# A change to a kernel

A Trainium2 kernel in raw Bass. Each change is traced through the code before it is run; then its result is given, and at the end why.

## The inputs

From the reference program:

~~~python
kernel_name = 'mk_adj_resnorm_d2_adj_r2_c1d30c'
~~~

The reference program's inputs, by name, type and shape:

~~~text
x: float32 [64, 128, 256]
adj: float32 [64, 128, 128]
nodemask: float32 [64, 128]
L0_gnn_Wqk: float32 [256, 512]
L0_gnn_Wv: float32 [256, 256]
L1_gnn_Wq_w: float32 [256, 256]
L1_gnn_Wq_b: float32 [256]
L1_gnn_Wk_w: float32 [256, 256]
L1_gnn_Wk_b: float32 [256]
L1_gnn_Wv_w: float32 [256, 256]
L1_gnn_Wv_b: float32 [256]
~~~

## The kernel

This version passes the check below. Lines that stand in the diff are not repeated here, as marked.

~~~python
from contextlib import ExitStack
import concourse.bass as bass
from concourse import mybir
F32 = mybir.dt.float32
F32R = mybir.dt.float32r
ALU = mybir.AluOpType
ACT = mybir.ActivationFunctionType
AX = mybir.AxisListType
GRAPHS, NODES, DIM = 64, 128, 256
HALVES = DIM // 128
PAIRS = GRAPHS // 2
PAIR_X = 2 * DIM
PAIR_N = 2 * NODES
ADJ_COLS = PAIR_N + 2
VAL_COLS = DIM + 2
EPS = 1e-5
# ... lines 17 to 24 stand in the diff
    ctx = ExitStack()
    with ctx:
        def sb(name, shape, dt=F32):
            return ctx.enter_context(nc.sbuf_tensor(name, shape, dt))
        def sem(name):
            return ctx.enter_context(nc.semaphore(name))
        def sems(name, n):
            return [sem(f"{name}{i}") for i in range(n)]
        p0 = sb("p0", [128, P0_COLS])
        p1 = sb("p1", [128, P1_COLS])
        wqkT = p0[:, 0:4 * DIM].rearrange("p (t a) -> p t a", t=4)
        wv0 = p0[:, 4 * DIM:P0_COLS].rearrange("p (t a) -> p t a", t=HALVES)
        wq1, wk1, wv1T = (p1[:, n * 2 * DIM:(n + 1) * 2 * DIM].rearrange("p (t a) -> p t a", t=HALVES)
                          for n in range(3))
        bq = p1[:, 6 * DIM:6 * DIM + 2]
        bk = p1[:, 6 * DIM + 2:6 * DIM + 4]
        bq_wide = sb("bq_wide", [128, HALVES, 128])
        bv_all = sb("bv_all", [128, DIM])
        ident = sb("ident", [128, 128])
        minus_half = sb("minus_half", [128, 4])
        w0_hi = sb("w0_hi", [128, HALVES, 2 * DIM], F32R)
        w0_lo = sb("w0_lo", [128, HALVES, 2 * DIM], F32R)
        at_hi = sb("at_hi", [128, HALVES, DIM], F32R)
        at_lo = sb("at_lo", [128, HALVES, DIM], F32R)
        wv1_hi = sb("wv1_hi", [128, HALVES, VAL_COLS], F32R)
        wv1_lo = sb("wv1_lo", [128, HALVES, VAL_COLS], F32R)
        z_bias = sb("z_bias", [128, HALVES])
        s_bias = sb("s_bias", [128, 1])
        x_raw = [sb(f"x_raw{i}", [128, PAIR_X]) for i in range(4)]
        adjt = [sb(f"adjt{i}", [128, ADJ_COLS]) for i in range(4)]
        xt_raw = [sb(f"xt_raw{i}", [128, PAIR_X]) for i in range(2)]
        xt_hi = [sb(f"xt_hi{i}", [128, HALVES, 2, 128], F32R) for i in range(2)]
        xt_lo = [sb(f"xt_lo{i}", [128, HALVES, 2, 128], F32R) for i in range(2)]
        x_hi = [sb(f"x_hi{i}", [128, PAIR_X], F32R) for i in range(2)]
        x_lo = [sb(f"x_lo{i}", [128, PAIR_X], F32R) for i in range(2)]
        adjm = sb("adjm", [128, PAIR_N])
        adjm_hi = [sb(f"adjm_hi{i}", [128, PAIR_N], F32R) for i in range(2)]
        adjm_lo = [sb(f"adjm_lo{i}", [128, PAIR_N], F32R) for i in range(2)]
        agg = sb("agg", [128, 2, DIM])
        w_col = sb("w_col", [128, 2])
        neg_max = sb("neg_max", [2, 1])
        exp_sum = sb("exp_sum", [2, 1])
        exp_row = sb("exp_row", [2, 128])
        inv_sum = sb("inv_sum", [2, 1])
        inv_diag = sb("inv_diag", [2, 2])
        p_col = sb("p_col", [128, 2])
        x1_sum = [sb(f"x1_sum{i}", [128, PAIR_X]) for i in range(2)]
        x1 = [sb(f"x1_{i}", [128, PAIR_X]) for i in range(2)]
        x1b = [sb(f"x1b{i}", [128, PAIR_X]) for i in range(2)]
        x1t = sb("x1t", [128, HALVES, 2, 128])
        x1t_hi = sb("x1t_hi", [128, HALVES, 2, 128], F32R)
        x1t_lo = sb("x1t_lo", [128, HALVES, 2, 128], F32R)
        z = sb("z", [128, HALVES, PAIR_N])
        val = sb("val", [128, 2, VAL_COLS])
        score_bias = sb("score_bias", [128, 2])
        exp_s = sb("exp_s", [128, PAIR_N])
        edge = sb("edge", [128, PAIR_N])
        den_inv = sb("den_inv", [128, 2])
        x2 = [sb(f"x2_{i}", [128, PAIR_X]) for i in range(4)]
        stats1 = sb("stats1", [128, 2, 6])
        stats2 = sb("stats2", [128, 2, 6])
        mean_var = sb("mean_var", [128, 4, 2])
        var_eps = sb("var_eps", [128, 4])
        rstd = sb("rstd", [128, 4])
        shift = sb("shift", [128, 4])
        ps = ctx.enter_context(nc.psum_tensor("ps", [128, 8, 512], F32))
        x1t_ps = ps[:, 0, :].rearrange("p (t g n) -> p t g n", t=HALVES, g=2)
        z_ps = ps[:, 0, :].rearrange("p (t n) -> p t n", t=HALVES)
        sum_ps = ps[:, 1:3, :]
        score_ps = ps[:, 1:3, 384:512]
        val_ps = ps[:, 3:5, :]
        y_ps = ps[:, 5:7, 0:DIM]
        agg_ps = ps[:, 5:7, DIM:2 * DIM]
# ... lines 98 to 113 stand in the diff
        xt_hi_done, x_hi_done, adjm_hi_done = sem("xt_hi_done"), sem("x_hi_done"), sem("adjm_hi_done")
        agg_copied = sems("agg_copied", 2)
        x1t_copied, row_exp_done, z_copied = sem("x1t_copied"), sem("row_exp_done"), sem("z_copied")
        val_copied, score_exp_done, x1_done, out_done = sem("val_copied"), sem("score_exp_done"), sem("x1_done"), sem("out_done")
        w_done = sems("w_done", 2)
        row_max_done, inv_sum_done, inv_diag_done, p_copied = sem("row_max_done"), sem("inv_sum_done"), sem("inv_diag_done"), sem("p_copied")
        x1_sum_done, stats1_done, x1t_hi_done, x1t_lo_done = sem("x1_sum_done"), sem("stats1_done"), sem("x1t_hi_done"), sem("x1t_lo_done")
        score_bias_done, edge_done, den_inv_done = sem("score_bias_done"), sem("edge_done"), sem("den_inv_done")
        x2_done, stats2_done = sem("x2_done"), sem("stats2_done")
        norms_ready = sem("norms_ready")
        mean_var_done, var_eps_done, shift_done = sem("mean_var_done"), sem("var_eps_done"), sem("shift_done")
        xt_lo_done, x_lo_done, adjm_done, adjm_lo_done = sem("xt_lo_done"), sem("x_lo_done"), sem("adjm_done"), sem("adjm_lo_done")
        x1b_done, rstd_done = sem("x1b_done"), sem("rstd_done")
        def graph(g, width=DIM):
            return slice(g * width, (g + 1) * width)
        def transfers4(u, r):
            return 4 * (u - r % 4) + 16
        def transfers2(u, r):
            return 8 * (u - r % 2) + 16
        def norms(t):
            return t + 2
        def slots(eng, slot):
            for t in range(FIRST, LOOP_FROM):
                slot(t, t)
            with eng.Fori(LOOP_FROM, LOOP_TO - UNROLL + 1, UNROLL) as base:
                for j in range(UNROLL):
                    slot(base + j, LOOP_FROM + j)
            for t in range(LOOP_TO, LAST + 1):
                slot(t, t)
        block = ctx.enter_context(nc.Block())
        @block.sync
        def _(sp):
            def load_x(u, r):
                sp.dma_start(x_raw[r % 4][:, :], x_pairs[u]).then_inc(x_loaded[r % 4], 16)
            def load_xt(u, r):
                sp.dma_start(xt_raw[r % 2][:, :], xt_pairs[u]).then_inc(xt_loaded[r % 2], 16)
            def load_adj(u, r):
                sp.dma_start(adjt[r % 4][:, :], adjt_pairs[u]).then_inc(adj_loaded[r % 4], 16)
            def slot(t, r):
                if exists(t + 3) and exists(t - 1):
                    sp.wait_ge(edge_done, t)
                    load_adj(t + 3, r + 3)
                if exists(t + 4) and exists(t + 2):
                    sp.wait_ge(xt_lo_done, t + 3)
                    load_xt(t + 4, r + 4)
                if exists(t + 4) and exists(t):
                    sp.wait_ge(x1_sum_done, t + 1)
                    load_x(t + 4, r + 4)
# ... lines 162 to 171 stand in the diff
                    sp.dma_start(bv_all[:, :], value_bias.partition_broadcast(128)).then_inc(bv_loaded, 16)
            for u in range(2, 4):
                load_adj(u, u)
                load_x(u, u)
            for q in out_stored:
                sp.sem_inc(q, 16)
            slots(sp, slot)
            for q in out_stored:
# ... lines 180 to 185 stand in the diff
                    nc.gpsimd.tensor_tensor(
                        xt_lo[(r + 3) % 2][:, :, :, :].rearrange("p t g n -> p (t g n)"), xt_raw[(r + 3) % 2][:, :],
# ... lines 188 to 202 stand in the diff
                        pool.wait_ge(x1_done, t + 1)
# ... lines 204 to 216 stand in the diff
                        pool.wait_ge(bv_loaded, 16)
                    nc.gpsimd.tensor_tensor(
                        x1b[r % 2][:, :].rearrange("p (g d) -> p g d", g=2),
                        x1[r % 2][:, :].rearrange("p (g d) -> p g d", g=2),
                        bv_all[:, :].unsqueeze(1).broadcast_to([128, 2, DIM]), ALU.add).then_inc(x1b_done, 1)
            nc.gpsimd.memset(ident[:, :], 0.0).then_inc(ident_zeroed, 1)
            nc.gpsimd.memset(minus_half[:, :], -0.5)
            nc.gpsimd.memset(wv1_hi[:, :, DIM:VAL_COLS].bitcast(F32), 0.0)
            nc.gpsimd.memset(wv1_lo[:, :, DIM:VAL_COLS].bitcast(F32), 0.0)
            nc.gpsimd.memset(val[:, :, DIM:DIM + 1], 1.0)
            nc.gpsimd.memset(val[:, :, DIM + 1:VAL_COLS], 0.0).then_inc(consts_ready, 1)
            pool.wait_ge(ident_zeroed, 1)
# ... lines 229 to 234 stand in the diff
            def copy_agg(u, g):
                act.wait_ge(y_done[g], u + 1)
# ... lines 237 to 248 stand in the diff
                    act.wait_ge(score_bias_done, t)
                    if exists(t - 2):
                        act.wait_ge(edge_done, t - 1)
                    for g in range(2):
                        last = nc.scalar.activation(exp_s[:, graph(g, NODES)], score_ps[:, g, :], ACT.Exp,
                                                    bias=score_bias[:, g:g + 1])
                    last.then_inc(score_exp_done, 1)
                if exists(t):
# ... lines 257 to 308 stand in the diff
            def weight(u, r, g):
                dve.wait_ge(agg_copied[g], u + 1)
                if exists(u - 1):
                    dve.wait_ge(w_row_done, u)
# ... lines 313 to 318 stand in the diff
                    if exists(t - 1):
                        dve.wait_ge(x1_done, t)
                    dve.wait_ge(p_copied, t + 2)
                    for g in range(2):
                        last = nc.vector.scalar_tensor_tensor(
                            out=x1_sum[(r + 1) % 2][:, graph(g)], in0=v0_ps[:, g, :], scalar=p_col[:, g:g + 1],
                            in1=x_raw[(r + 1) % 4][:, graph(g)], op0=ALU.mult, op1=ALU.add)
                    last.then_inc(x1_sum_done, 1)
                if exists(t - 1):
                    dve.wait_ge(score_exp_done, t)
                    if exists(t - 2):
                        dve.wait_ge(sum_done, t - 1)
                    nc.vector.tensor_tensor(edge[:, :], exp_s[:, :], adjt[(r - 1) % 4][:, 0:PAIR_N], ALU.mult)\
                        .then_inc(edge_done, 1)
                if exists(t):
                    dve.wait_ge(x1t_copied, t + 1)
                    nc.vector.tensor_copy(x1t_hi[:, :, :, :], x1t[:, :, :, :]).then_inc(x1t_hi_done, 1)
                if exists(t):
                    dve.wait_ge(x1t_hi_done, t + 1)
                    nc.vector.tensor_tensor(x1t_lo[:, :, :, :], x1t[:, :, :, :], x1t_hi[:, :, :, :].bitcast(F32),
                                            ALU.subtract).then_inc(x1t_lo_done, 1)
                if exists(t + 1):
                    dve.wait_ge(x1_sum_done, t + 2)
                    for g in range(2):
                        last = nc.vector.bn_stats(stats1[:, g, :], x1_sum[(r + 1) % 2][:, graph(g)])
                    last.then_inc(stats1_done, 1)
                if exists(t + 1) or exists(t - 2):
                    dve.wait_ge(norms_ready, 1)
                    if exists(t):
                        dve.wait_ge(shift_done, norms(t) - 1)
                    if exists(t + 1):
                        dve.wait_ge(stats1_done, t + 2)
                    if exists(t - 2):
                        dve.wait_ge(stats2_done, t - 1)
                    for g in range(2):
                        if exists(t + 1):
                            last = nc.vector.bn_aggr(mean_var[:, g, :], stats1[:, g, :])
                        if exists(t - 2):
                            last = nc.vector.bn_aggr(mean_var[:, 2 + g, :], stats2[:, g, :])
                    last.then_inc(mean_var_done, 1)
                    dve.wait_ge(mean_var_done, norms(t))
                    nc.vector.tensor_scalar(var_eps[:, :], mean_var[:, :, 1], EPS, None, ALU.add).then_inc(var_eps_done, 1)
# ... lines 361 to 366 stand in the diff
                    dve.wait_ge(x1b_done, t)
                    dve.wait_ge(out_stored[(r - 1) % 4], transfers4(t - 1, r - 1))
                    dve.wait_ge(den_inv_done, t)
                    for g in range(2):
                        last = nc.vector.scalar_tensor_tensor(
                            out=x2[(r - 1) % 4][:, graph(g)], in0=sum_ps[:, g, 0:DIM], scalar=den_inv[:, g:g + 1],
                            in1=x1b[(r - 1) % 2][:, graph(g)], op0=ALU.mult, op1=ALU.add)
                    last.then_inc(x2_done, 1)
                if exists(t + 1) or exists(t - 2):
                    dve.wait_ge(rstd_done, norms(t))
                    nc.vector.scalar_tensor_tensor(out=shift[:, :], in0=mean_var[:, :, 0], scalar=-1.0, in1=rstd[:, :],
                                                   op0=ALU.mult, op1=ALU.mult).then_inc(shift_done, 1)
                if exists(t + 2):
                    dve.wait_ge(w_row_done, t + 3)
                    nc.vector.tensor_reduce(neg_max[:, :], w_row_ps, AX.X, ALU.max, negate=True).then_inc(row_max_done, 1)
                if exists(t + 2):
                    dve.wait_ge(row_exp_done, t + 3)
                    nc.vector.reciprocal(inv_sum[:, :], exp_sum[:, :]).then_inc(inv_sum_done, 1)
# ... lines 385 to 390 stand in the diff
                        last = nc.vector.bn_stats(stats2[:, g, :], x2[(r - 1) % 4][:, graph(g)])
                    last.then_inc(stats2_done, 1)
                if exists(t + 2):
                    dve.wait_ge(p_col_done, t + 3)
                    if exists(t + 1):
                        dve.wait_ge(x1_sum_done, t + 2)
                    nc.vector.tensor_copy(p_col[:, :], p_col_ps).then_inc(p_copied, 1)
                if exists(t):
                    dve.wait_ge(val_copied, t + 1)
# ... lines 400 to 420 stand in the diff
        def _(pe):
            def split_product(out, parts):
                for n, (s_hi, s_lo, m_hi, m_lo) in enumerate(parts):
                    nc.tensor.matmul(out, s_hi, m_hi, start=(n == 0), stop=False)
                    nc.tensor.matmul(out, s_hi, m_lo, start=False, stop=False)
                    mm = nc.tensor.matmul(out, s_lo, m_hi, start=False, stop=(n == len(parts) - 1))
                return mm
            def layer0(u, r, g):
                pe.wait_ge(adjm_lo_done, u + 1)
# ... lines 430 to 441 stand in the diff
                    if exists(t - 1):
                        pe.wait_ge(z_copied, t)
                    for g in range(2):
                        for k in range(HALVES):
                            c = g * DIM + k * 128
                            mm = nc.tensor.transpose(x1t_ps[:, k, g, :], x1[r % 2][:, c:c + 128], ident[:, :])
                    mm.then_inc(x1t_done, 1)
# ... lines 449 to 454 stand in the diff
                    for g in range(2):
                        mm = nc.tensor.matmul(sum_ps[:, g, 0:VAL_COLS], edge[:, graph(g, NODES)], val[:, g, :],
                                              start=True, stop=True)
# ... lines 458 to 463 stand in the diff
                            at_hi[:, k, c], at_lo[:, k, c], x1t_hi[:, k, :, :].rearrange("p g n -> p (g n)"),
                            x1t_lo[:, k, :, :].rearrange("p g n -> p (g n)")) for k in range(HALVES)])
                    mm.then_inc(z_done, 1)
                    for g in range(2):
                        mm = split_product(val_ps[:, g, 0:VAL_COLS], [(
                            x1t_hi[:, k, g, :], x1t_lo[:, k, g, :], wv1_hi[:, k, :], wv1_lo[:, k, :])
                            for k in range(HALVES)])
                    mm.then_inc(val_done, 1)
                if exists(t + 2):
# ... lines 473 to 478 stand in the diff
                        mm = split_product(v0_ps[:, g, :], [(
                            xt_hi[r % 2][:, k, g, :], xt_lo[r % 2][:, k, g, :],
                            w0_hi[:, k, DIM:2 * DIM], w0_lo[:, k, DIM:2 * DIM]) for k in range(HALVES)])
                    mm.then_inc(v0_done, 1)
                for g in range(2):
                    if exists(t):
                        if g == 0:
                            pe.wait_ge(z_copied, t + 1)
                            if exists(t - 1):
                                pe.wait_ge(x2_done, t)
                        for k in range(HALVES):
                            mm = nc.tensor.matmul(score_ps[:, g, :], z[:, k, graph(g, NODES)], x1t[:, k, g, :],
                                                  start=(k == 0), stop=(k == HALVES - 1))
                        if g == 1:
                            mm.then_inc(score_done, 1)
                    if g == 0 and exists(t + 2):
# ... lines 495 to 524 stand in the diff
    import concourse.bacc as bacc
    from concourse.bass_utils import run_bass_kernel_spmd
    a = {name: np.asarray(value) for name, value in inputs.items()}
    def rows(w):
        return w.reshape(-1, 128, w.shape[-1]).transpose(1, 0, 2).reshape(128, -1)
    x = a["x"].reshape(PAIRS, 2, NODES, HALVES, 128)
    adjt = a["adj"].reshape(PAIRS, 2, NODES, NODES).transpose(0, 3, 1, 2).reshape(PAIRS, NODES, PAIR_N)
    mask = a["nodemask"].reshape(PAIRS, 2, NODES).transpose(0, 2, 1)
    arrays = {
        "x_pairs": x.transpose(0, 2, 1, 3, 4).reshape(PAIRS, NODES, PAIR_X),
        "xt_pairs": x.transpose(0, 4, 3, 1, 2).reshape(PAIRS, 128, PAIR_X),
        "adjt_pairs": np.concatenate([adjt, mask], axis=2),
        "params0": np.concatenate([rows(a["L0_gnn_Wqk"].T), rows(a["L0_gnn_Wv"])], axis=1),
        "params1": np.concatenate([rows(a["L1_gnn_Wq_w"]), rows(a["L1_gnn_Wk_w"]), rows(a["L1_gnn_Wv_w"].T),
                                   rows(a["L1_gnn_Wq_b"][:, None]), rows(a["L1_gnn_Wk_b"][:, None])], axis=1),
        "value_bias": a["L1_gnn_Wv_b"],
    }
    arrays = {name: np.ascontiguousarray(value) for name, value in arrays.items()}
    nc = bacc.Bacc("TRN2", target_bir_lowering=False, num_devices=1)
    args = [nc.dram_tensor(name, value.shape, F32, kind="ExternalInput").ap() for name, value in arrays.items()]
    out = nc.dram_tensor("out_pairs", (PAIRS, NODES, PAIR_X), F32, kind="ExternalOutput").ap()
    build(nc, *args, out)
    result = run_bass_kernel_spmd(nc, [arrays], core_ids=[0]).results[0]["out_pairs"]
    return result.reshape(PAIRS, NODES, 2, DIM).transpose(0, 2, 1, 3).reshape(GRAPHS, NODES, DIM)
~~~

## The check

Each version is built for the chip and then run in the instruction-level simulator with its race detector on. The run must end, and the outputs must be finite and agree with the reference within bounds. A version can fail by a data race, a semaphore race, a deadlock, NaN or inf, wrong values, a read of memory that it has not written, or a refusal by the build. The simulator fills memory that was never written with NaN and refuses most reads of bytes that still belong to an earlier tile. The race detector takes semaphore waits and drains, with what follows from them, as order. Queue order serves between TensorE's matmuls and transposes, except in the row-tile case below; on another engine it does not order a compute instruction's write after an earlier compute instruction's read, whatever the distance. It also counts as data races, when nothing orders them, two engines on one PSUM bank and 32-partition quadrant, reads included; two matmuls from different row tiles of one tiling mode into one bank and quadrant; and two Pool instructions in which different Q7 cores both read or both write the same 16 partitions, the cores being counted from each operand's start partition. A wait on an engine's compute instruction covers its earlier compute instructions. Most reads of SBUF or PSUM bytes last written under another tensor's name are refused, padding included.

## Change 1, to the kernel above

~~~diff
--- before.py
+++ after.py
@@ -17,8 +17,9 @@
 ATT_SCALE = 1.0 / 16.0
 P0_COLS = 4 * DIM + HALVES * DIM
 P1_COLS = 3 * HALVES * DIM + 2 * HALVES
+WARM_UP = 12
 LOOP_FROM, LOOP_TO, UNROLL = 4, 28, 4
-FIRST, LAST = -3, PAIRS + 2
+FIRST, LAST = -2, PAIRS + 2
 def exists(pair):
     return not isinstance(pair, int) or 0 <= pair < PAIRS
 def build(nc, x_pairs, xt_pairs, adjt_pairs, params0, params1, value_bias, out_pairs):
@@ -98,16 +99,17 @@
         w_row_ps = ps[0:2, 5, 0:NODES]
         p_col_ps = ps[:, 6, 0:2]
         v0_ps = ps[:, 7, :].rearrange("p (g d) -> p g d", g=2)
-        m0_ps = ps[:, 5, :].rearrange("p (t a) -> p t a", t=HALVES)
-        at_ps = ps[:, 6, :].rearrange("p (t a) -> p t a", t=HALVES)
-        bias_ps = ps[:, 7, :]
-        params0_loaded, params1_loaded, bv_loaded = sem("params0_loaded"), sem("params1_loaded"), sem("bv_loaded")
+        m0_ps = ps[:, 7, :].rearrange("p (t a) -> p t a", t=HALVES)
+        at_ps = ps[:, 3, :].rearrange("p (t a) -> p t a", t=HALVES)
+        bias_ps = ps[:, 4, :]
+        wqk_loaded, wv0_loaded, params1_loaded, bv_loaded = sem("wqk_loaded"), sem("wv0_loaded"), sem("params1_loaded"), sem("bv_loaded")
         x_loaded, adj_loaded, xt_loaded = sems("x_loaded", 4), sems("adj_loaded", 4), sems("xt_loaded", 2)
         out_stored = sems("out_stored", 4)
         ident_zeroed, ident_ready, consts_ready = sem("ident_zeroed"), sem("ident_ready"), sem("consts_ready")
         bq_widened = sem("bq_widened")
         m0_done, at_done, bias_done = sem("m0_done"), sem("at_done"), sem("bias_done")
-        w0_hi_done, w0_lo_done, w1_hi_done, w1_lo_done = sem("w0_hi_done"), sem("w0_lo_done"), sem("w1_hi_done"), sem("w1_lo_done")
+        m0_hi_done, m0_lo_done, wv0_hi_done, wv0_lo_done = sem("m0_hi_done"), sem("m0_lo_done"), sem("wv0_hi_done"), sem("wv0_lo_done")
+        wv1_hi_done, at_hi_done, bias_hi_done, w1_lo_done = sem("wv1_hi_done"), sem("at_hi_done"), sem("bias_hi_done"), sem("w1_lo_done")
         y_done = sems("y_done", 2)
         x1t_done, w_row_done, p_col_done, v0_done = sem("x1t_done"), sem("w_row_done"), sem("p_col_done"), sem("v0_done")
         sum_done, z_done, val_done, score_done = sem("sum_done"), sem("z_done"), sem("val_done"), sem("score_done")
@@ -162,10 +164,12 @@
                 if exists(t - 3):
                     sp.wait_ge(out_done, t - 2)
                     sp.dma_start(out_pairs[t - 3], x2[(r - 3) % 4][:, :]).then_inc(out_stored[(r - 3) % 4], 16)
-            sp.dma_start(p0[:, :], params0).then_inc(params0_loaded, 16)
+            sp.dma_start(p0[:, 0:4 * DIM], params0[:, 0:4 * DIM]).then_inc(wqk_loaded, 16)
             for u in range(2):
                 load_adj(u, u)
                 load_xt(u, u)
+                if u == 0:
+                    sp.dma_start(p0[:, 4 * DIM:P0_COLS], params0[:, 4 * DIM:P0_COLS]).then_inc(wv0_loaded, 16)
                 load_x(u, u)
                 if u == 0:
                     sp.dma_start(p1[:, :], params1).then_inc(params1_loaded, 16)
@@ -180,6 +184,20 @@
                 sp.wait_ge(q, 16 + 16 * PAIRS // 4)
         @block.gpsimd
         def _(pool):
+            def mask_adj(u, r):
+                pool.wait_ge(adj_loaded[r % 4], transfers4(u, r))
+                if exists(u - 1):
+                    pool.wait_ge(adjm_lo_done, u)
+                a = adjt[r % 4]
+                nc.gpsimd.tensor_tensor(
+                    adjm[:, :].rearrange("p (g n) -> p g n", g=2),
+                    a[:, 0:PAIR_N].rearrange("p (g n) -> p g n", g=2),
+                    a[:, PAIR_N:ADJ_COLS].unsqueeze(2).broadcast_to([128, 2, NODES]), ALU.mult)\
+                    .then_inc(adjm_done, 1)
+            def split_adjm(u, r):
+                pool.wait_ge(adjm_hi_done, u + 1)
+                nc.gpsimd.tensor_tensor(adjm_lo[r % 2][:, :], adjm[:, :],
+                                        adjm_hi[r % 2][:, :].bitcast(F32), ALU.subtract).then_inc(adjm_lo_done, 1)
             def slot(t, r):
                 if exists(t + 3):
                     pool.wait_ge(xt_hi_done, t + 4)
@@ -188,15 +206,7 @@
                         xt_hi[(r + 3) % 2][:, :, :, :].rearrange("p t g n -> p (t g n)").bitcast(F32), ALU.subtract)\
                         .then_inc(xt_lo_done, 1)
                 if exists(t + 3):
-                    pool.wait_ge(adj_loaded[(r + 3) % 4], transfers4(t + 3, r + 3))
-                    if exists(t + 2):
-                        pool.wait_ge(adjm_lo_done, t + 3)
-                    a = adjt[(r + 3) % 4]
-                    nc.gpsimd.tensor_tensor(
-                        adjm[:, :].rearrange("p (g n) -> p g n", g=2),
-                        a[:, 0:PAIR_N].rearrange("p (g n) -> p g n", g=2),
-                        a[:, PAIR_N:ADJ_COLS].unsqueeze(2).broadcast_to([128, 2, NODES]), ALU.mult)\
-                        .then_inc(adjm_done, 1)
+                    mask_adj(t + 3, r + 3)
                 if exists(t + 1) or exists(t - 2):
                     pool.wait_ge(var_eps_done, norms(t))
                     if exists(t):
@@ -204,13 +214,12 @@
                     if exists(t - 3):
                         pool.wait_ge(out_done, t - 2)
                     nc.gpsimd.tensor_tensor(rstd[:, :], var_eps[:, :], minus_half[:, :], ALU.pow).then_inc(rstd_done, 1)
-                if exists(t + 3):
+                if exists(t + 3) and r + 3 >= 2:
                     pool.wait_ge(x_hi_done, t + 4)
                     nc.gpsimd.tensor_tensor(x_lo[(r + 3) % 2][:, :], x_raw[(r + 3) % 4][:, :],
                                             x_hi[(r + 3) % 2][:, :].bitcast(F32), ALU.subtract).then_inc(x_lo_done, 1)
-                    pool.wait_ge(adjm_hi_done, t + 4)
-                    nc.gpsimd.tensor_tensor(adjm_lo[(r + 3) % 2][:, :], adjm[:, :],
-                                            adjm_hi[(r + 3) % 2][:, :].bitcast(F32), ALU.subtract).then_inc(adjm_lo_done, 1)
+                if exists(t + 3):
+                    split_adjm(t + 3, r + 3)
                 if exists(t):
                     pool.wait_ge(x1_done, t + 1)
                     if isinstance(t, int) and t == 0:
@@ -229,6 +238,8 @@
             nc.gpsimd.affine_select(out=ident[:, :], in_=ident[:, :], compare_op=ALU.not_equal, fill=1.0, base=0,
                                     pattern=[[-1, 128]], channel_multiplier=1).then_inc(ident_ready, 1)
             pool.wait_ge(consts_ready, 1)
+            mask_adj(0, 0)
+            split_adjm(0, 0)
             slots(pool, slot)
         @block.scalar
         def _(act):
@@ -237,12 +248,30 @@
                 if exists(u - 1):
                     act.wait_ge(w_done[g], u)
                 nc.scalar.copy(agg[:, g, :], agg_ps[:, g, :]).then_inc(agg_copied[g], 1)
+            def split_xt(u, r):
+                act.wait_ge(xt_loaded[r % 2], transfers2(u, r))
+                if exists(u - 2):
+                    act.wait_ge(v0_done, u - 1)
+                nc.scalar.copy(xt_hi[r % 2][:, :, :, :].rearrange("p t g n -> p (t g n)"),
+                               xt_raw[r % 2][:, :]).then_inc(xt_hi_done, 1)
+            def split_x(u, r):
+                act.wait_ge(x_loaded[r % 4], transfers4(u, r))
+                nc.scalar.copy(x_hi[r % 2][:, :], x_raw[r % 4][:, :]).then_inc(x_hi_done, 1)
+            def split_adjm(u, r):
+                act.wait_ge(adjm_done, u + 1)
+                nc.scalar.copy(adjm_hi[r % 2][:, :], adjm[:, :]).then_inc(adjm_hi_done, 1)
             def norm(out, in_, first, done):
                 for g in range(2):
                     n = first + g
                     last = nc.scalar.activation(out[:, graph(g)], in_[:, graph(g)], ACT.Identity,
                                                 bias=shift[:, n:n + 1], scale=rstd[:, n:n + 1])
                 last.then_inc(done, 1)
+            def norm1(u, r):
+                if exists(u):
+                    act.wait_ge(shift_done, norms(u - 1))
+                    if exists(u - 2):
+                        act.wait_ge(x1b_done, u - 1)
+                    norm(x1[r % 2], x1_sum[r % 2], 0, x1_done)
             def slot(t, r):
                 if exists(t - 1):
                     act.wait_ge(score_done, t)
@@ -257,52 +286,52 @@
                     act.wait_ge(x1t_done, t + 1)
                     nc.scalar.copy(x1t[:, :, :, :], x1t_ps).then_inc(x1t_copied, 1)
                 if exists(t + 3):
-                    act.wait_ge(xt_loaded[(r + 3) % 2], transfers2(t + 3, r + 3))
-                    if exists(t + 1):
-                        act.wait_ge(v0_done, t + 2)
-                    nc.scalar.copy(xt_hi[(r + 3) % 2][:, :, :, :].rearrange("p t g n -> p (t g n)"),
-                                   xt_raw[(r + 3) % 2][:, :]).then_inc(xt_hi_done, 1)
+                    split_xt(t + 3, r + 3)
                 if exists(t + 2):
                     copy_agg(t + 2, 0)
                 if exists(t + 3):
-                    act.wait_ge(x_loaded[(r + 3) % 4], transfers4(t + 3, r + 3))
-                    nc.scalar.copy(x_hi[(r + 3) % 2][:, :], x_raw[(r + 3) % 4][:, :]).then_inc(x_hi_done, 1)
+                    split_x(t + 3, r + 3)
                 if exists(t + 2):
                     copy_agg(t + 2, 1)
                 if exists(t - 3):
                     act.wait_ge(shift_done, norms(t) - 1)
                     norm(x2[(r - 3) % 4], x2[(r - 3) % 4], 2, out_done)
                 if exists(t + 3):
-                    act.wait_ge(adjm_done, t + 4)
-                    nc.scalar.copy(adjm_hi[(r + 3) % 2][:, :], adjm[:, :]).then_inc(adjm_hi_done, 1)
+                    split_adjm(t + 3, r + 3)
+                if r == -2:
+                    act.wait_ge(params1_loaded, 16)
+                    act.wait_ge(consts_ready, 1)
+                    nc.scalar.copy(wv1_hi[:, :, 0:DIM], wv1T).then_inc(wv1_hi_done, 1)
                 if exists(t):
                     act.wait_ge(z_done, t + 1)
                     for m in range(HALVES):
                         last = nc.scalar.activation(z[:, m, :], z_ps[:, m, :], ACT.Identity, bias=z_bias[:, m:m + 1])
                     last.then_inc(z_copied, 1)
+                if r < 0:
+                    norm1(t + 1, r + 1)
                 if exists(t + 2):
                     act.wait_ge(row_max_done, t + 3)
                     nc.scalar.activation(exp_row[:, :], w_row_ps, ACT.Exp, bias=neg_max[:, 0:1],
                                          accum_out=exp_sum[:, 0:1]).then_inc(row_exp_done, 1)
-                if exists(t + 1):
-                    act.wait_ge(shift_done, norms(t))
-                    if exists(t - 1):
-                        act.wait_ge(x1b_done, t)
-                    norm(x1[(r + 1) % 2], x1_sum[(r + 1) % 2], 0, x1_done)
+                if r == -2:
+                    act.wait_ge(at_done, 1)
+                    nc.scalar.copy(at_hi[:, :, :], at_ps).then_inc(at_hi_done, 1)
+                if r == -1:
+                    act.wait_ge(bias_done, 1)
+                    nc.scalar.copy(wv1_hi[:, :, DIM], bias_ps[:, 2:4]).then_inc(bias_hi_done, 1)
+                    act.wait_ge(w1_lo_done, 1)
+                if r >= 0:
+                    norm1(t + 1, r + 1)
                 if exists(t):
                     act.wait_ge(val_done, t + 1)
                     nc.scalar.copy(val[:, :, 0:DIM], val_ps[:, :, 0:DIM]).then_inc(val_copied, 1)
-            act.wait_ge(params0_loaded, 16)
-            nc.scalar.copy(w0_hi[:, :, DIM:2 * DIM], wv0)
+            split_adjm(0, 0)
+            split_xt(0, 0)
             act.wait_ge(m0_done, 1)
-            nc.scalar.activation(w0_hi[:, :, 0:DIM], m0_ps, ACT.Copy, scale=ATT_SCALE).then_inc(w0_hi_done, 1)
-            act.wait_ge(params1_loaded, 16)
-            act.wait_ge(consts_ready, 1)
-            nc.scalar.copy(wv1_hi[:, :, 0:DIM], wv1T)
-            act.wait_ge(at_done, 1)
-            nc.scalar.copy(at_hi[:, :, :], at_ps)
-            act.wait_ge(bias_done, 1)
-            nc.scalar.copy(wv1_hi[:, :, DIM], bias_ps[:, 2:4]).then_inc(w1_hi_done, 1)
+            nc.scalar.activation(w0_hi[:, :, 0:DIM], m0_ps, ACT.Copy, scale=ATT_SCALE).then_inc(m0_hi_done, 1)
+            split_x(0, 0)
+            act.wait_ge(wv0_loaded, 16)
+            nc.scalar.copy(w0_hi[:, :, DIM:2 * DIM], wv0).then_inc(wv0_hi_done, 1)
             slots(act, slot)
         @block.vector
         def _(dve):
@@ -313,6 +342,10 @@
                 nc.vector.tensor_tensor_reduce(agg[:, g, :], y_ps[:, g, :], agg[:, g, :],
                                                adjt[r % 4][:, PAIR_N + g:PAIR_N + g + 1], 0.0, ALU.mult, ALU.add,
                                                w_col[:, g:g + 1]).then_inc(w_done[g], 1)
+            def split_x(u, r):
+                dve.wait_ge(x_hi_done, u + 1)
+                nc.vector.tensor_tensor(x_lo[r % 2][:, :], x_raw[r % 4][:, :], x_hi[r % 2][:, :].bitcast(F32),
+                                        ALU.subtract).then_inc(x_lo_done, 1)
             def slot(t, r):
                 if exists(t + 1):
                     dve.wait_ge(v0_done, t + 2)
@@ -361,6 +394,8 @@
                 if exists(t + 2):
                     for g in range(2):
                         weight(t + 2, r + 2, g)
+                if r == -2:
+                    split_x(1, 1)
                 if exists(t - 1):
                     dve.wait_ge(sum_done, t)
                     nc.vector.reciprocal(den_inv[:, :], sum_ps[:, :, DIM]).then_inc(den_inv_done, 1)
@@ -385,6 +420,17 @@
                     dve.wait_ge(inv_sum_done, t + 3)
                     nc.vector.tensor_scalar(inv_diag[:, :], ident[0:2, 0:2], inv_sum[:, 0:1], None, ALU.mult)\
                         .then_inc(inv_diag_done, 1)
+                if r == -2:
+                    dve.wait_ge(wv1_hi_done, 1)
+                    nc.vector.tensor_tensor(wv1_lo[:, :, 0:DIM], wv1T, wv1_hi[:, :, 0:DIM].bitcast(F32), ALU.subtract)
+                    dve.wait_ge(at_hi_done, 1)
+                    nc.vector.tensor_tensor(at_lo[:, :, :], at_ps, at_hi[:, :, :].bitcast(F32), ALU.subtract)
+                if r == -1:
+                    dve.wait_ge(bias_hi_done, 1)
+                    nc.vector.tensor_tensor(wv1_lo[:, :, DIM], bias_ps[:, 2:4], wv1_hi[:, :, DIM].bitcast(F32), ALU.subtract)
+                    nc.vector.tensor_copy(z_bias[:, :], bias_ps[:, 0:2])
+                    nc.vector.tensor_copy(s_bias[:, :], bias_ps[:, 4:5]).then_inc(w1_lo_done, 1)
+                    dve.wait_ge(w1_lo_done, 1)
                 if exists(t - 1):
                     dve.wait_ge(x2_done, t)
                     for g in range(2):
@@ -400,21 +446,21 @@
                     nc.vector.tensor_scalar(score_bias[:, :], val_ps[:, :, DIM], s_bias[:, 0:1], None, ALU.add)\
                         .then_inc(score_bias_done, 1)
             nc.vector.memset(mean_var[:, :, :], 1.0).then_inc(norms_ready, 1)
-            dve.wait_ge(w0_hi_done, 1)
-            nc.vector.tensor_tensor(w0_lo[:, :, DIM:2 * DIM], wv0, w0_hi[:, :, DIM:2 * DIM].bitcast(F32), ALU.subtract)
+            dve.wait_ge(xt_hi_done, 1)
+            nc.vector.tensor_tensor(xt_lo[0][:, :, :, :].rearrange("p t g n -> p (t g n)"), xt_raw[0][:, :],
+                                    xt_hi[0][:, :, :, :].rearrange("p t g n -> p (t g n)").bitcast(F32), ALU.subtract)\
+                .then_inc(xt_lo_done, 1)
+            dve.wait_ge(m0_hi_done, 1)
             nc.vector.scalar_tensor_tensor(
                 out=w0_lo[:, :, 0:DIM], in0=m0_ps, scalar=ATT_SCALE,
-                in1=w0_hi[:, :, 0:DIM].bitcast(F32), op0=ALU.mult, op1=ALU.subtract).then_inc(w0_lo_done, 1)
+                in1=w0_hi[:, :, 0:DIM].bitcast(F32), op0=ALU.mult, op1=ALU.subtract).then_inc(m0_lo_done, 1)
+            split_x(0, 0)
+            dve.wait_ge(wv0_hi_done, 1)
+            nc.vector.tensor_tensor(w0_lo[:, :, DIM:2 * DIM], wv0, w0_hi[:, :, DIM:2 * DIM].bitcast(F32), ALU.subtract)\
+                .then_inc(wv0_lo_done, 1)
             dve.wait_ge(params1_loaded, 16)
             nc.vector.tensor_copy(bq_wide[:, :, :], bq.unsqueeze(2).broadcast_to([128, HALVES, 128])).then_inc(bq_widened, 1)
-            dve.wait_ge(w1_hi_done, 1)
             dve.wait_ge(norms_ready, 1)
-            nc.vector.tensor_tensor(wv1_lo[:, :, 0:DIM], wv1T, wv1_hi[:, :, 0:DIM].bitcast(F32), ALU.subtract)
-            nc.vector.tensor_tensor(at_lo[:, :, :], at_ps, at_hi[:, :, :].bitcast(F32), ALU.subtract)
-            nc.vector.tensor_tensor(wv1_lo[:, :, DIM], bias_ps[:, 2:4], wv1_hi[:, :, DIM].bitcast(F32), ALU.subtract)
-            nc.vector.tensor_copy(z_bias[:, :], bias_ps[:, 0:2])
-            nc.vector.tensor_copy(s_bias[:, :], bias_ps[:, 4:5]).then_inc(w1_lo_done, 1)
-            dve.wait_ge(w1_lo_done, 1)
             dve.wait_ge(ident_ready, 1)
             slots(dve, slot)
         @block.tensor
@@ -430,12 +476,34 @@
                 if exists(u - 1):
                     pe.wait_ge(w_done[g], u)
                     pe.wait_ge(p_copied, u)
+                if r < 2:
+                    pe.wait_ge(xt_lo_done, u + 1)
+                    pe.wait_ge(x_lo_done, u + 1)
                 n = graph(g, NODES)
                 split_product(agg_ps[:, g, :], [(adjm_hi[r % 2][:, n], adjm_lo[r % 2][:, n],
                                                  x_hi[r % 2][:, graph(g)], x_lo[r % 2][:, graph(g)])])
+                if r == 0:
+                    pe.wait_ge(m0_lo_done, 1)
                 split_product(y_ps[:, g, :], [(xt_hi[r % 2][:, k, g, :], xt_lo[r % 2][:, k, g, :],
                                                w0_hi[:, k, 0:DIM], w0_lo[:, k, 0:DIM]) for k in range(HALVES)])\
                     .then_inc(y_done[g], 1)
+            def fold_scores():
+                pe.wait_ge(params1_loaded, 16)
+                for m in range(HALVES):
+                    for k in range(HALVES):
+                        mm = nc.tensor.matmul(at_ps[:, m, :], wk1[:, k, m * 128:(m + 1) * 128], wq1[:, k, :],
+                                              start=(k == 0), stop=(k == HALVES - 1))
+                mm.then_inc(at_done, 1)
+            def fold_biases():
+                for n, (w, b) in enumerate(((wq1, bk), (wk1, bq))):
+                    for m in range(HALVES):
+                        for k in range(HALVES):
+                            nc.tensor.matmul(bias_ps[:, 2 * n + m:2 * n + m + 1], w[:, k, m * 128:(m + 1) * 128],
+                                             b[:, k:k + 1], start=(k == 0), stop=(k == HALVES - 1))
+                pe.wait_ge(bq_widened, 1)
+                for k in range(HALVES):
+                    mm = nc.tensor.matmul(bias_ps[:, 4:5], bq_wide[:, k, :], bk[:, k:k + 1], start=(k == 0), stop=(k == HALVES - 1))
+                mm.then_inc(bias_done, 1)
             def slot(t, r):
                 if exists(t):
                     pe.wait_ge(x1_done, t + 1)
@@ -449,6 +517,10 @@
                 if exists(t + 2):
                     for g in range(2):
                         layer0(t + 2, r + 2, g)
+                if r == -2:
+                    fold_scores()
+                if r == -1:
+                    fold_biases()
                 if exists(t - 1):
                     pe.wait_ge(edge_done, t)
                     pe.wait_ge(val_copied, t)
@@ -458,6 +530,8 @@
                     mm.then_inc(sum_done, 1)
                 if exists(t):
                     pe.wait_ge(x1t_lo_done, t + 1)
+                    if r == 0:
+                        pe.wait_ge(w1_lo_done, 1)
                     for m in range(HALVES):
                         c = slice(m * 128, (m + 1) * 128)
                         mm = split_product(z_ps[:, m, :], [(
@@ -473,6 +547,8 @@
                     for g in range(2):
                         pe.wait_ge(w_done[g], t + 3)
                     nc.tensor.transpose(w_row_ps, w_col[:, :], ident[:, :]).then_inc(w_row_done, 1)
+                    if r + 2 == 0:
+                        pe.wait_ge(wv0_lo_done, 1)
                     if exists(t + 1):
                         pe.wait_ge(x1_sum_done, t + 2)
                     for g in range(2):
@@ -495,30 +571,15 @@
                         pe.wait_ge(inv_diag_done, t + 3)
                         nc.tensor.matmul(p_col_ps, exp_row[:, :], inv_diag[:, :], start=True, stop=True)\
                             .then_inc(p_col_done, 1)
-            pe.wait_ge(params0_loaded, 16)
+            pe.wait_ge(ident_ready, 1)
+            for _ in range(WARM_UP):
+                nc.tensor.matmul(ps[:, 0, 0:128], ident[:, :], ident[:, :], start=True, stop=True)
+            pe.wait_ge(wqk_loaded, 16)
             for m in range(HALVES):
                 for k in range(HALVES):
                     mm = nc.tensor.matmul(m0_ps[:, m, :], wqkT[:, k, m * 128:(m + 1) * 128], wqkT[:, 2 + k, :],
                                           start=(k == 0), stop=(k == HALVES - 1))
             mm.then_inc(m0_done, 1)
-            pe.wait_ge(params1_loaded, 16)
-            for m in range(HALVES):
-                for k in range(HALVES):
-                    mm = nc.tensor.matmul(at_ps[:, m, :], wk1[:, k, m * 128:(m + 1) * 128], wq1[:, k, :],
-                                          start=(k == 0), stop=(k == HALVES - 1))
-            mm.then_inc(at_done, 1)
-            for n, (w, b) in enumerate(((wq1, bk), (wk1, bq))):
-                for m in range(HALVES):
-                    for k in range(HALVES):
-                        nc.tensor.matmul(bias_ps[:, 2 * n + m:2 * n + m + 1], w[:, k, m * 128:(m + 1) * 128],
-                                         b[:, k:k + 1], start=(k == 0), stop=(k == HALVES - 1))
-            pe.wait_ge(bq_widened, 1)
-            for k in range(HALVES):
-                mm = nc.tensor.matmul(bias_ps[:, 4:5], bq_wide[:, k, :], bk[:, k:k + 1], start=(k == 0), stop=(k == HALVES - 1))
-            mm.then_inc(bias_done, 1)
-            pe.wait_ge(w0_lo_done, 1)
-            pe.wait_ge(w1_lo_done, 1)
-            pe.wait_ge(ident_ready, 1)
             slots(pe, slot)
 def kernel(**inputs):
     import numpy as np
~~~

### Trace

1. The diff, hunk by hunk.
- Constants: `WARM_UP = 12`; `FIRST` goes from -3 to -2.
- PSUM: `m0_ps` moves to bank 7, `at_ps` to bank 3, `bias_ps` to bank 4. `params0_loaded` splits into `wqk_loaded` and `wv0_loaded`, and the weight semaphores are split finer.
- Sync: `p0` arrives in two DMAs.
- Pool: helpers `mask_adj` and `split_adjm`; pair 0 runs before the slots; `x_lo` only for pairs 2 and up.
- Scalar: helpers; pair 0's splits in the prologue; weight copies in slots -2 and -1; `norm1` earlier when r < 0.
- Vector: `xt_lo` of pair 0 and `x_lo` of pairs 0 and 1 move here, with `xt_lo_done` and `x_lo_done`; layer-1 weight splits go to slots -2 and -1.
- Tensor: new waits in `layer0`; `fold_scores` in slot -2; `fold_biases` in slot -1; waits on `w1_lo_done` and `wv0_lo_done`; 12 warm-up matmuls into bank 0.

2. Does dropping slot -3 lose work or shift a count? Slot -3 held only `exists(t + 3)` work for pair 0. Its xt_hi, x_hi, adjm_hi, adjm, adjm_lo, xt_lo and x_lo steps all reappear in prologues. `norms(-1)` is 1, and the first bn_aggr is at t=-1, so those counts hold. In the Fori loop r is 4 to 7, so no `r == -2`, `r == -1` or `r < 0` branch is emitted there. No count is lost.

3. Bank 7. PE writes m0; ACT reads after `m0_done`; DVE reads after `m0_hi_done`. PE next writes bank 7 with v0 of pair 0, after `pe.wait_ge(wv0_lo_done, 1)`. That DVE instruction follows the m0_lo one, so both readers are finished. y of pair 0 reads w0_hi and w0_lo after `m0_lo_done`. Closed.

4. Banks 3 and 4. `fold_scores` writes bank 3, ACT copies at_hi after `at_done`, and DVE forms at_lo after `at_hi_done`. The bias bank follows `bias_done`, then `bias_hi_done`. The first val product, at t=0, comes after `pe.wait_ge(w1_lo_done, 1)`, which follows all of these readers on DVE. Bias groups in bank 4 run one after another, so a start flag that clears bits leaves finished sums as data, as the Trainium skill's page "PSUM — Partial Sum Buffer" states. The warm-up in bank 0 reads ident after `ident_ready`, and the next writer there is PE itself. Closed.

5. Is there a deadlock in slot -2? ACT: split_xt(1), copy_agg(0,0), split_x(1), copy_agg(0,1), adjm_hi(1), wv1_hi, exp_row, at_hi. DVE: weights of pair 0, split_x(1), row max, reciprocal, inv_diag, then waits for `wv1_hi_done` and `at_hi_done`. PE: layer0(0), fold_scores, then w_row. at_hi needs `at_done`, which PE gives before w_row; exp_row needs the row max, which DVE gives before its wait for at_hi. No cycle.

6. Slot -1. ACT copies agg of pair 1, then `norm1(0)` waits shift_done >= 1. DVE needs `weight(1, ...)` first, which those copies feed, and rstd from Pool, whose waits are met by ACT's xt_hi(2) and var_eps. exp_row precedes the bias copy; DVE's reciprocal precedes its wait for `bias_hi_done`; PE's fold_biases needs only `bq_widened` from the prologue. No cycle.

7. `x_lo_done` now has two producers: DVE for pairs 0 and 1, Pool from pair 2. Can Pool's increment meet the PE wait of 1 or 2? Pool for pair 2 waits `x_hi_done >= 3`. ACT issues that copy after copy_agg(1,0), which waits `y_done[0] >= 2`. PE gives that after `pe.wait_ge(x_lo_done, u + 1)` with u=1. So both DVE increments precede Pool's first one. The repeated wait of 2 for g=1 was already satisfied. Closed. The same chain covers the overwrites of x_hi[0] and x_lo[0].

8. `xt_lo_done` also has two producers. DVE's prologue:
`dve.wait_ge(xt_hi_done, 1)`, subtract from `xt_raw[0]`, `.then_inc(xt_lo_done, 1)`.
Pool in slot -2 does pair 1: `pool.wait_ge(xt_hi_done, t + 4)`, which is 2, then `.then_inc(xt_lo_done, 1)`.
Is DVE's increment ordered before Pool's? Pool earlier waits for `adj_loaded[0]`, `adjm_hi_done` and its own semaphores. The second xt_hi increment comes from ACT's split_xt(1,1), which waits `xt_loaded[1] >= 16`; `exists(-1)` is false, so there is no v0 wait.
ACT's earlier waits are adjm_done (Pool), xt_loaded[0] (DMA), m0_done (PE), x_loaded[0] and wv0_loaded (DMA). PE reaches m0_done after ident_ready and wqk_loaded alone. No link in that chain waits on DVE. The two increments are unordered.

9. Which waits can take the wrong one? SP in slot t=-2 has exists(2) and exists(0) true: `sp.wait_ge(xt_lo_done, t + 3)` is a wait for 1, and then `load_xt(2, 2)` writes xt_raw[0]. Pool's pair-1 increment alone brings the semaphore to 1. DVE's subtract still reads `xt_raw[0]` at that point on a schedule where DVE lags. SP has no earlier wait that covers DVE: the preceding `edge_done` branch needs exists(-3), false, and the prologue of SP has no DVE wait in the printed lines. So one wait can be met by either of two unordered increments, and the load behind it depends on which.

10. PE's `pe.wait_ge(xt_lo_done, u + 1)` with u=0 has the same ambiguity. There the data is covered by `x_lo_done >= 1`, since DVE does split_x(0) after xt_lo(0). The semaphore ambiguity stays. Could PE's wait come before Pool's increment in any enforced order? Pool's pair-1 step needs only ACT's prologue, not layer0(0), so no.

11. On a usual schedule DVE finishes early: ACT does the m0 copy, split_x(0) and the wv0 copy before xt_hi(1). The values would then be right, so the fault is one of ordering rather than of numbers. With the unmet order, the load into xt_raw[0] against DVE's read is a data race that follows from the same semaphore.

12. Remaining places. z_bias and s_bias: ACT waits `w1_lo_done` in slot -1, and DVE waits on it too. The Pool memsets of wv1_lo's pad columns precede `ident_ready`, which DVE waits for before the slots. wv1_hi is copied after `consts_ready`. mask_adj(1) waits adjm_lo_done >= 1. These close.

13. Weighing. Banks, deadlock, weights and x_lo_done hold. The single fault is `xt_lo_done`, incremented once by DVE and then by Pool with no order between, while SP and PE wait for the value 1. The forecast is a semaphore race, with the data race on xt_raw[0] as its consequence.

Verdict before the run: it fails with a semaphore race (chance of passing: 14 in 100).

### Result

The version failed with a semaphore race.

~~~text
SemaphoreRace: Pool (I-243) increments semaphore 174:xt_lo_done from 1 to 2 and is not ordered after SP (I-71)'s wait for it >= 1, which can be met by DVE (I-912) (incremented it to 1) and also by this update: on hardware the wait may pass after either.
~~~

## Trying a fix

Steps 8 and 9 found this: Pool's I-243 raises xt_lo_done from 1 to 2 unordered with DVE's I-912, and SP's I-71 waits for 1 before load_xt(2, 2). Pool's pair-1 increment must follow DVE's; x_lo_done already has such order.

~~~diff
--- before.py
+++ after.py
@@ -202,4 +202,6 @@
                 if exists(t + 3):
                     pool.wait_ge(xt_hi_done, t + 4)
+                    if r == -2:
+                        pool.wait_ge(xt_lo_done, 1)
                     nc.gpsimd.tensor_tensor(
                         xt_lo[(r + 3) % 2][:, :, :, :].rearrange("p t g n -> p (t g n)"), xt_raw[(r + 3) % 2][:, :],
~~~

Only DVE's prologue increment can meet Pool's new wait, so Pool's increment follows the one that the SP and PE waits for 1 count. The load into xt_raw[0] then follows DVE's subtract. DVE needs only ACT's first xt_hi copy, which needs Pool's prologue mask, so no cycle arises. Counts and space stay the same. The remaining risk is a fault in the new prologue that this one hid. Chance of passing: 88 in 100.

The patched version passed the check.

The pass confirms that this added order is enough for the check; the patched version was not run on a chip. The patch cures the fault: Pool's pair-1 increment now follows DVE's subtract from `xt_raw[0]`, so SP's load does too. It gives up the possible overlap of Pool's pair-1 `xt_lo` subtract with DVE's pair-0 one. A semaphore of its own for DVE's increment, with recounted waits, would likely keep that overlap.

## Why change 1 failed

The rule is the message's own: a wait must not be open to an increment that is ordered neither after the wait nor after the increments that it counted. Before the change Pool made both the pair-0 and the pair-1 increments of `xt_lo_done` in slot order, so the second always followed the one that SP counted.

A chip is exposed too: if Pool's increment came first, the DMA could overwrite `xt_raw[0]` while DVE still reads it for `xt_lo[0]`. No order in the code forbids that, though ACT issues three other copies between its first and second `xt_hi` copies; that schedule was not run.

The trace in hindsight. The forecast was right. Steps 8 and 9 decided it: step 8 shows that nothing orders the DVE and Pool increments, and step 9 finds SP's wait for 1 ahead of `load_xt(2, 2)`. Step 10 is loose in saying that Pool's pair-1 step needs only ACT's prologue: it also needs `split_xt(1, 1)`, ACT's first copy in slot -2, but that waits for nothing from `layer0(0)`, so the step's conclusion stands. The message names SP's wait and not PE's, so it does not test step 10; the order added in the patched version serves PE's wait for 1 as well. Step 7's `x_lo_done` claim holds: Pool's increment to 3 is ordered after both DVE increments that PE's waits for 2 count, which is enough even for the repeated wait with g=1. The patched version keeps that semaphore as it was and passes.

To carry over. When one item's work moves to another engine but keeps incrementing the old semaphore by the same amount, check each wait on it that is not already satisfied by what its engine has waited for: the old producer's next increment, where the wait does not count it, must be ordered after the new producer's increment that the wait counts, or after the wait itself. If it is ordered after neither, add a wait that supplies one of these orders, or give the new producer a semaphore of its own and recount the values.
